# A change to a kernel

A Trainium2 kernel in raw Bass. Each change is traced through the code before it is run; then its result is given, and at the end why.

## The inputs

From the reference program:

~~~python
kernel_name = 'mk_conv_seq_d2_conv_nhwc256_r4_bc0e19'
~~~

The reference program's inputs, by name, type and shape:

~~~text
x: float32 [16, 56, 56, 64]
L0_conv_gamma: float32 [64]
L0_conv_beta: float32 [64]
L1_conv_n1_g: float32 [64]
L1_conv_n1_b: float32 [64]
L1_conv_n2_g: float32 [64]
L1_conv_n2_b: float32 [64]
L1_conv_w1: float32 [2, 8, 8, 8]
L1_conv_b1: float32 [2, 8, 8]
L1_conv_w2: float32 [2, 8, 8, 8]
L1_conv_b2: float32 [2, 8, 8]
L1_conv_mw1: float32 [64, 256]
L1_conv_mb1: float32 [256]
L1_conv_mw2: float32 [256, 64]
L1_conv_mb2: float32 [64]
~~~

## The kernel

This version passes the check below. Parts that the changes do not touch are left out, as marked.

~~~python
from contextlib import ExitStack
import numpy as np
import concourse.bass as bass
from concourse import mybir
F32 = mybir.dt.float32
F32R = mybir.dt.float32r
I32 = mybir.dt.int32
ALU = mybir.AluOpType
ACT = mybir.ActivationFunctionType
AX_X = mybir.AxisListType.X
B, H, W, C = 16, 56, 56, 64
N_TOK = B * H * W
NB = 8
BS = C // NB
HID = 4 * C
KF = H // 2 + 1
PAIRS = B // 2
ROWS = 2 * H
FREE = W * C
WP = W // 2
CH = C // 2
KR = 2 * KF
KHP = (KF + 1) // 2
SPEC = KF * KF
EPS_COV, EPS_LN, LAM = 1e-3, 1e-5, 0.01
# ... lines 26 to 31 left out
BANK_X, BANK_M, BANK_HID = 0, 3, 4
# ... lines 33 to 42 left out
    B_READERS[L1 + _k] = ("dve",)
def b_done(who, k):
# ... lines 45 to 50 stand in the diff
    for k, b in enumerate(banks):
        out.append((last[b], k <= last[b] and b not in banks[:k]))
# ... lines 53 to 59 stand in the diff
for _s in range(SLICES):
    C_ORDER += [("hid", _s, m, v) for m in range(2) for v in range(2)]
# ... lines 62 to 70 left out
C_BANK = [BANK_HID + 2 * what[2] + what[3] if what[0] == "hid" else BANK_M for what in C_ORDER]
C_BEFORE = before_in_bank(C_BANK)
C_ACT_DONE = {what: n + 1 for n, what in enumerate(what for what in C_ORDER if what[0] != "out")}
# ... lines 74 to 81 stand in the diff
    at, out = 0, {}
    for name, n in cols.items():
# ... lines 84 to 86 left out
def build(nc, x, consts, params, out):
    c_at, c_n = offsets(CONST_COLS)
    p_at, p_n = offsets(PARAM_COLS)
    x_v = x.rearrange("(t b) h w c -> t (b h) (w c)", b=2)
    out_v = out.rearrange("(t b) h w c -> t (b h) (w c)", b=2)
    with ExitStack() as ctx:
        def sb(name, shape, dtype=F32):
            return ctx.enter_context(nc.sbuf_tensor(name, shape, dtype))
        def sem(name):
            return ctx.enter_context(nc.semaphore(name))
        cst = sb("cst", [128, c_n])
        prm = sb("prm", [128, p_n])
        def cc(name, rows=128):
            return cst[0:rows, c_at[name][0]:c_at[name][1]]
        def pp(name, rows=128):
            return prm[0:rows, p_at[name][0]:p_at[name][1]]
        ident = cc("ident")
        wy = sb("wy", [128, 128])
        w1s = sb("w1s", [128, 512])
        w2s = sb("w2s", [128, 256])
        mw1s = sb("mw1s", [128, HID])
        hbias = sb("hbias", [128, 2])
        b1_dc = sb("b1_dc", [128, 2])
        negm = sb("negm", [128, 1])
        CW = 130
        xin = sb("xin", [ROWS, FREE])
        ybuf = sb("ybuf", [ROWS, FREE])
# ... lines 114 to 117 left out
        xT = sb("xT", [128, WP * ROWS])
# ... lines 119 to 124 left out
        oslice = sb("oslice", [ROWS, 2, SW * C])
        layer2 = sb("layer2", [128, L2_BUFS, 512])
        clamped = sb("clamped", [128, L2_BUFS, 512])
# ... lines 128 to 150 stand in the diff
        mult = sb("mult", [C, 2])
# ... lines 152 to 169 stand in the diff
        norm1_step = sem("norm1_step")
        r_begun, h0_scaled, p_first, h_scaled = sem("r_begun"), sem("h0_scaled"), sem("p_first"), sem("h_scaled")
        shrunk, y_ready = sem("shrunk"), sem("y_ready")
        h_ready, r_ready = sem("h_ready"), sem("r_ready")
        n2_ready = sem("n2_ready")
        stored = [sem("stored0"), sem("stored1")]
        bank = [psum[:, j, :] for j in range(8)]
# ... lines 177 to 185 left out
        h_tok = h_nat.rearrange("p (j w h) -> p w j h", j=CH, h=2)
        def quarter(q, cols):
            return slice(q * WP // 4 * cols, (q + 1) * WP // 4 * cols)
        def bc(ap2, n):
            return ap2.unsqueeze(2).broadcast_to((ROWS, n, C))
        def row(name, n):
            return pp(name, ROWS).unsqueeze(1).broadcast_to((ROWS, n, C))
# ... lines 193 to 202 left out
        with nc.Block() as block:
            @block.sync
            def _(sp):
# ... lines 206 to 229 stand in the diff
                load(2)
                for i in range(1, PAIRS - 2):
                    sp.wait_ge(pe_a, (i + 1) * A_CHUNKS + 7)
# ... lines 233 to 238 left out
                sp.wait_ge(stored[0], 16 * 4 * PAIRS)
                sp.wait_ge(stored[1], 16 * 3 * PAIRS)
            @block.gpsimd
# ... lines 242 to 248 stand in the diff
                nc.gpsimd.memset(u_r[:], 0.0).then_inc(s_ones, 1)
                y4 = ybuf[:].rearrange("p (w j h) -> p w j h", j=CH, h=2)
                r4 = [t.rearrange("p (w j h) -> p w j h", j=CH, h=2) for t in rf]
                def scale_and_bias(i):
# ... lines 253 to 255 left out
                    pool.wait_ge(norm1_step, 4 * i + 4)
                    nc.gpsimd.tensor_tensor(h4, h4, g, ALU.mult).then_inc(h_scaled, 1)
                    pool.wait_ge(h_scaled, i)
                    nc.gpsimd.tensor_tensor(h4, h4, b, ALU.add).then_inc(h_ready, 1)
                def first_residual():
                    h4 = h_nat.rearrange("p (j w h) -> p j w h", j=CH, h=2)
                    y3, r3 = (t.rearrange("p (w c) -> p w c", c=C) for t in (ybuf[:], rf[0]))
                    pool.wait_ge(norm1_step, 4)
                    nc.gpsimd.tensor_tensor(r3, y3, row("b1", W), ALU.add).then_inc(r_begun, 1)
                    pool.wait_ge(pe_b, S2)
                    nc.gpsimd.tensor_tensor(h4, h4, pp("g1", ROWS).rearrange("p (j h) -> p j h", h=2).unsqueeze(2)
                                            .broadcast_to((ROWS, CH, W, 2)), ALU.mult).then_inc(h0_scaled, 1)
                    pool.wait_ge(r_begun, 1)
                    pool.wait_ge(h0_scaled, 1)
                    nc.gpsimd.tensor_tensor(r4[0], r4[0], h_tok, ALU.add).then_inc(r_ready, 1)
                def residual(i):
                    pool.wait_ge(h_ready, i)
                    for k in range(2):
# ... lines 274 to 276 left out
                        nc.gpsimd.tensor_tensor(r4[i % 2][:, ws], h_tok[:, ws], y4[:, ws], ALU.add).then_inc(r_ready, 1)
# ... lines 278 to 285 left out
                pool.wait_ge(s_prm, 16)
# ... lines 287 to 296 left out
            def _(dve):
# ... lines 298 to 303 left out
                def covariance_and_factor():
                    count = [0]
                    def link(ins, wait=True):
                        ins.then_inc(s_dve, 1)
                        count[0] += 1
                        if wait:
                            dve.wait_ge(s_dve, count[0])
                    dve.wait_ge(s_pilot, 1)
                    nc.vector.tensor_copy(pilot[:], pil).then_inc(s_pilot_sb, 1)
                    dve.wait_ge(s_pilot_sb, 1)
                    dve.wait_ge(s_ones, 3)
# ... lines 315 to 321 stand in the diff
                    def centre(t):
                        dve.wait_ge(s_x[t % 4], 16 * (t // 4) + (0 if t % 4 == 0 else 16))
                        if t >= 2:
                            dve.wait_ge(s_gram, t - 1)
                        centred(t, slice(0, WP * CW), slice(0, FREE)).then_inc(s_cent, 1)
                    for q in range(4):
# ... lines 328 to 373 stand in the diff
                            link(nc.vector.scalar_tensor_tensor(
                                ahead_v[:, k % 2:k % 2 + 1], row_k[:, 1:2], inv, cc("minus", C)[:, k:k + 1],
                                ALU.mult, ALU.mult), wait=False)
                        link(nc.vector.scalar_tensor_tensor(
                            mult[:, k % 2:k % 2 + 1], now[:, k:k + 1], inv, cc("below", C)[:, k:k + 1],
                            ALU.mult, ALU.mult))
# ... lines 380 to 405 stand in the diff
                        last = nc.vector.bn_stats(stats[:, w, :], src[:, w * C:(w + 1) * C])
                    return last
                def mean_rstd(i, ln, half=None):
                    count = [1]
                    ws = slice(0, W) if half is None else slice(WP * half, WP * half + WP)
                    def link(ins):
                        ins.then_inc(ln_step[ln], 1)
                        count[0] += 1
                        return count[0]
# ... lines 415 to 418 left out
                    mean, dev, var, rstd, t = (small[:, 5 * ln + j, ws] for j in range(5))
# ... lines 420 to 435 left out
                    return t[:, k * WP * C:(k + 1) * WP * C].rearrange("p (w c) -> p w c", c=C)
                def multiply_rstd(i, k):
# ... lines 438 to 444 stand in the diff
                            last.then_inc(ln_step[0], 1)
                def ln1_subtract(i, k):
                    ws = slice(k * WP, (k + 1) * WP)
                    if i == 1 and k == 0:
                        dve.wait_ge(r_ready, 1)
                    nc.vector.tensor_tensor(h_tok[:, ws], ybuf[:].rearrange("p (w j h) -> p w j h", j=CH, h=2)[:, ws],
                                            small[:, 0, ws].unsqueeze(2).unsqueeze(2).broadcast_to((ROWS, WP, CH, 2)),
                                            ALU.subtract).then_inc(norm1_step, 1)
                def ln1_rstd(i, k):
                    dve.wait_ge(norm1_step, norm_count(i, 2 * k + 1))
                    nc.vector.tensor_tensor(half_h(k), half_h(k),
                                            small[:, 3, k * WP:(k + 1) * WP].unsqueeze(1).unsqueeze(3).broadcast_to((ROWS, CH, WP, 2)),
                                            ALU.mult).then_inc(norm1_step, 1)
                def ln2(i):
                    mean_rstd(i, 1)
                    if i < PAIRS - 2:
                        ev_whiten(i + 2, [0])
                    for k in range(2):
                        multiply_rstd(i, k)
# ... lines 464 to 477 stand in the diff
                        for dst, src, bias in layer_1_parts(k):
                            last = nc.vector.tensor_scalar(dst, src, bias, 0.0, ALU.add, ALU.max)
                        last.then_inc(b_dve, 1)
                def ev_layer_2(i, cs):
                    for c in cs:
# ... lines 483 to 487 left out
                        nc.vector.tensor_tensor(
# ... lines 489 to 491 left out
                            ALU.add).then_inc(b_dve, 1)
# ... lines 493 to 506 left out
                def ev_inv_h(i, ks):
                    for k in ks:
# ... lines 509 to 513 left out
                        nc.vector.tensor_tensor(r, bank[B_BANK[FIN + k]][0:ROWS, 0:7 * C].rearrange("p (j w) -> p w j", w=WP),
                                                r, ALU.add).then_inc(b_dve, 1)
# ... lines 516 to 520 left out
                def step(i, ahead, behind):
# ... lines 522 to 531 left out
                    if behind:
# ... lines 533 to 536 left out
                            ln2_stats(i - 1, k)
# ... lines 538 to 543 stand in the diff
                           lambda: ev_layer_2(i, [2]), lambda: (ev_layer_2(i, [3]), next_(ln1_stats, [2])))
# ... lines 545 to 557 left out
                def last_mlp(i):
# ... lines 559 to 568 left out
                    for s in range(1, SLICES):
# ... lines 570 to 583 stand in the diff
                for i in range(1, PAIRS - 1):
                    step(i, True, True)
                step(PAIRS - 1, False, True)
                last_mlp(PAIRS - 1)
            @block.tensor
            def _(pe):
                def covariance():
# ... lines 591 to 624 stand in the diff
                        rows = elim[:, j % 2, k:k + C + 1]
                        pe.wait_ge(s_dve, DV_COV + 4 * j)
                        one = nc.tensor.matmul(rowk_ps[k % 2], ident[0:C, k:k + 1].broadcast_to((C, C)), rows,
                                               start=True, stop=(k == 0))
                        if k > 0:
                            pe.wait_ge(s_dve, DV_COV + 4 * j + 2)
# ... lines 631 to 638 stand in the diff
                    j, earlier = B_BEFORE[k]
# ... lines 640 to 650 left out
                def free_c(i, k):
# ... lines 652 to 659 left out
                        pe.wait_ge(c_act, i * C_ACT + C_ACT_DONE[C_ORDER[j]])
# ... lines 661 to 691 stand in the diff
                        pe.wait_ge(norm1_step, 4)
# ... lines 693 to 704 left out
                def dft_w(i):
                    pe.wait_ge(b_act, i * B_ACT + b_done("act", S2 - 1))
                    for k in range(8):
                        t = free_b(i, S2 + k)
                        for j in range(min(4, KF - 4 * k)):
                            last = nc.tensor.matmul(t[:, j * 4 * KF:(j + 1) * 4 * KF], u_r[0:ROWS, (4 * k + j) * 128:(4 * k + j + 1) * 128],
# ... lines 711 to 716 stand in the diff
                        a, z = L1_PARTS[part]
# ... lines 718 to 725 left out
                                    one.then_inc(pe_b, 1)
# ... lines 727 to 733 stand in the diff
                        for r in range(2):
                            last = nc.tensor.matmul(t[C * r:C * r + C, j * C:j * C + C], o_g[:, at:at + C],
                                                    w2s[:, 128 * half + C * r:128 * half + C * r + C],
# ... lines 737 to 743 left out
                            last = nc.tensor.matmul(t[:, j * 112:j * 112 + 112], y_v[:, 4 * k + j, :], cc("invw"),
                                                    start=True, stop=True)
# ... lines 746 to 754 left out
                            one = nc.tensor.matmul(t[d][0:ROWS, 0:7 * C], cc("invh")[rows, ROWS * m:ROWS * m + ROWS], g[rows],
                                                   start=(m == 0), stop=(m == 1))
# ... lines 757 to 803 left out
                def step(i, ahead, ahead2, behind):
# ... lines 805 to 822 left out
                    dft_w(i)
# ... lines 824 to 829 stand in the diff
                    pe.wait_ge(b_dve, i * B_DVE + b_done("dve", L2 - 1))
# ... lines 831 to 853 left out
                    if behind:
# ... lines 855 to 860 stand in the diff
                transpose_x(1, range(7))
                step(0, True, True, False)
                for i in range(1, PAIRS - 2):
# ... lines 864 to 872 left out
                turn_out(PAIRS - 1, SLICES - 1)
            @block.scalar
            def _(act):
# ... lines 876 to 882 stand in the diff
                        if i > 1 and k == 2:
# ... lines 884 to 888 left out
                def scaled_dft_w(k, n):
                    t = bank[B_BANK[S2 + k]][:, 0:n * 4 * KF].rearrange("p (k s h w) -> p s h k w", s=2, h=2, w=KF)
                    for h in range(2):
                        last = nc.scalar.activation(p_v[:, :, h, 4 * k:4 * k + n, :], t[:, :, h], ACT.Identity,
                                                    scale=pp("g1c")[:, h:h + 1])
                        if k == 0:
                            last.then_inc(p_first, 1)
                    if k == 0:
                        act.wait_ge(p_first, 2)
                        for h in range(2):
                            last = nc.scalar.activation(p_v[:, 0, h, 0, 0:1], t[:, 0, h, 0, 0:1], ACT.Identity,
                                                        bias=b1_dc[:, h:h + 1], scale=pp("g1c")[:, h:h + 1])
                    last.then_inc(b_act, 1)
                def ev_dft_w(i):
                    for k in range(8):
# ... lines 904 to 909 left out
                        nc.scalar.copy(p_v[:, :, :, 4 * k:4 * k + n, :].rearrange("p s h k w -> p (s h) k w"), t).then_inc(b_act, 1)
# ... lines 911 to 926 left out
                def gelu(i, s, m):
                    for v in range(2):
                        k = C_AT["hid", s, m, v]
                        act.wait_ge(pe_c, i * C_CHUNKS + k + 1)
                        nc.scalar.activation(hid[:, s % 2, m, v, :], bank[C_BANK[k]][:, 0:4 * ROWS], ACT.Gelu,
                                             bias=hbias[:, m:m + 1]).then_inc(c_act, 1)
                def ev_mlp_t(i, s):
                    k = C_AT["mlp", s]
                    act.wait_ge(pe_c, i * C_CHUNKS + k + 1)
                    nc.scalar.activation(mlp_t[:], bank[C_BANK[k]][:, 0:4 * ROWS], ACT.Identity,
                                         bias=pp("mb2")).then_inc(c_act, 1)
# ... lines 938 to 948 left out
                def step(i, ahead2, behind):
# ... lines 950 to 969 left out
                    slice_(3, first_inv_w)
# ... lines 971 to 983 stand in the diff
                step(PAIRS - 1, False, True)
                ev_mlp_t(PAIRS - 2, SLICES - 1)
                ev_n2(PAIRS - 1, 0)
                for s in range(SLICES):
                    mlp(PAIRS - 1, s, lambda j: None)
# ... lines 989 to 995 stand in the diff
    c = np.zeros((128, n), np.float32)
# ... lines 997 to 1001 left out
    f1 = np.zeros((2, H, KF, 2, 2))
# ... lines 1003 to 1006 left out
    f2 = np.zeros((W, 2, 2, 2, KF))
# ... lines 1008 to 1045 left out
def layout(i):
# ... lines 1047 to 1054 left out
    G = CH // BS
    w1 = i["L1_conv_w1"].reshape(2, 2, G, BS, BS)
    w2 = i["L1_conv_w2"].reshape(2, 2, G, BS, BS)
# ... lines 1058 to 1070 left out
    put("mw1", np.tile(mix(i["L1_conv_mw1"]), (2, 1)))
# ... lines 1072 to 1082 left out
    b1c = np.zeros((2, 2, CH, 2), np.float32)
# ... lines 1084 to 1086 left out
    put("g2", np.tile(mix(i["L1_conv_n2_g"]), 2).reshape(128, 1))
# ... lines 1088 to 1104 left out
~~~

## The check

Each version is built for the chip and then run in the instruction-level simulator with its race detector on. The run must end, and the outputs must be finite and agree with the reference within bounds. A version can fail by a data race, a semaphore race, a deadlock, NaN or inf, wrong values, a read of memory that it has not written, or a refusal by the build. The simulator fills memory that was never written with NaN and refuses most reads of bytes that still belong to an earlier tile.

## Change 1, to the kernel above

~~~diff
--- before.py
+++ after.py
@@ -45,6 +45,10 @@
     return sum(who in readers for readers in B_READERS[:k + 1])
 B_ACT, B_DVE = (b_done(who, B_CHUNKS - 1) for who in ("act", "dve"))
 X_BESIDE = {1: [[0], [], [1], []], 2: [[2], [], [3], []], 3: [[4], [5], [6], []]}
+def x_bank(i, k):
+    if i == 0:
+        return 5 + k % 2
+    return BANK_M if i == 1 and k % 2 == 1 else BANK_X
 def before_in_bank(banks):
     last = {b: k for k, b in enumerate(banks)}
     out = []
@@ -53,7 +57,10 @@
         last[b] = k
     return out
 B_BANK = [(1, 2, 4, 5, 6, 7)[k % 6] if k < L2 else 1 + k % 2 for k in range(B_CHUNKS)]
-FIRST_WHITEN = (0, 1, 2, 3, 0, 1, 2)
+FIRST_WHITEN = (0, 1, 2, 3, 4, 5, 6)
+Y0_DVE = 40
+WIDE = 4
+ORDER = (4, 0, 1, 2, 3, 5, 6, 7)
 WHITEN = (BANK_X,) * 5 + (1, 2)
 B_BEFORE = before_in_bank(B_BANK)
 C_ORDER = [("n2", 0)]
@@ -74,8 +81,8 @@
 C_ACT, C_DVE = len(C_ACT_DONE), SLICES
 def out_done(s):
     return s + 1
-CONST_COLS = {"f1": 2 * KR, "f2": 4 * KF, "invw": 112, "invh": 2 * ROWS, "mask1": 256, "mask2": 128,
-              "below": C, "minus": C, "ident": 128}
+CONST_COLS = {"ident": 128, "below": C, "minus": C, "f1": 2 * KR, "f2": 4 * KF, "invw": 112, "invh": 2 * ROWS,
+              "mask1": 256, "mask2": 128}
 PARAM_COLS = {"w1": 512, "w2": 256, "mw1": HID, "mw2": 2 * C, "beta": C, "g1": C, "b1": C, "mb2": 1,
               "fb2": 128, "gamma": 1, "g2": 1, "b2": 1, "fb1": 2, "mb1": 2, "g1c": 2, "b1c": 2}
 def offsets(cols):
@@ -128,23 +135,29 @@
         stats = sb("stats", [ROWS, W, 6])
         small = sb("small", [ROWS, 10, W])
         psum = ctx.enter_context(nc.psum_tensor("psum", [128, 8, 512], F32))
-        s_cst, s_prm, s_x = sem("s_cst"), sem("s_prm"), [sem(f"s_x{j}") for j in range(4)]
+        s_ident, s_cst, s_prm, s_x = sem("s_ident"), sem("s_cst"), sem("s_prm"), [sem(f"s_x{j}") for j in range(4)]
         s_ones, s_pilot, s_pilot_sb = sem("s_ones"), sem("s_pilot"), sem("s_pilot_sb")
         s_cent, s_gram = sem("s_cent"), sem("s_gram")
         s_first, s_cent_part = [sem(f"s_first{q}") for q in range(4)], sem("s_cent_part")
+        s_last = [sem(f"s_last{q}") for q in range(4)]
         s_dve, s_pe = sem("s_dve"), sem("s_pe")
-        gram = psum[:, 0, 0:CW]
-        pil = psum[:, 1, 0:C]
-        row_ps = psum[0:1, 2, 0:C]
-        outer_ps = psum[0:C, 3, 0:C]
-        mcol_ps = psum[:, 4, 0:1]
+        s_negm, s_mw1, s_b1, s_beta, x0_ready, s_mlp_ps, s_mlp, s_masked = (sem(n) for n in ("s_negm", "s_mw1", "s_b1", "s_beta", "x0_ready", "s_mlp_ps", "s_mlp", "s_masked"))
+        h0_shift, h0_sub = sem("h0_shift"), sem("h0_sub")
+        gram = psum[:, 7, 0:CW]
+        pil = psum[:, 6, 0:C]
+        row_ps = psum[0:1, 6, 64:64 + C]
+        outer_ps = psum[0:C, 7, 256:256 + C]
+        mcol_ps = psum[:, 7, 320:321]
         rowk_ps = [psum[0:C, 5 + j, 0:C + 1] for j in range(2)]
         wt_ps = psum[0:C, 7, 0:C]
-        hb_ps = psum[:, 4, 8:10]
-        mwm_ps = psum[:, 4, 128:128 + HID]
+        hb_ps = psum[:, BANK_M, 0:2]
+        mwm_ps = psum[:, BANK_M, 128:128 + HID]
         pilot = sb("pilot", [128, C])
         pilot_w = sb("pilot_w", [ROWS, 128])
-        gtmp = sb("gtmp", [C, C + 2])
+        gtmp = sb("gtmp", [C, C + 1])
+        eps_i = sb("eps_i", [C, C])
+        one_row = sb("one_row", [1, ROWS])
+        beta_row = sb("beta_row", [1, C])
         elim = sb("elim", [C, 2, 2 * C])
         ahead_v = sb("ahead_v", [C, 2])
         pivot_inv = sb("pivot_inv", [C, 2])
@@ -152,18 +165,19 @@
         rowd = sb("rowd", [1, 4 * C])
         scol = sb("scol", [C, 4])
         ediag = sb("ediag", [C, C])
-        DV_WEIGHTS = 8
-        DV_MEAN = DV_WEIGHTS + 11
-        DV_COV = DV_MEAN + 1
-        DV_DIAG = DV_COV + 4 * (C - 1) - 1 + 3
+        DV_IDENT = 3
+        DV_GRAM = DV_IDENT + 3
+        DV_ROW = DV_GRAM + 1
+        DV_NEG = DV_ROW + 2
+        DV_COV = DV_NEG + 2
+        DV_ELIM = DV_COV + 4 * (C - 1) - 1
+        DV_DIAG = DV_ELIM + 3
         DV_W = DV_DIAG + 1 + 3 * 3 + 2
         DV_WY = DV_W + 2
-        DV_ALL = DV_WY + 2
-        PE_MEAN, PE_HB = 3, 5
         xbuf = [xin, ybuf, fbuf, n2]
         cent = [hbuf, rbuf]
         x_in, pe_a, pe_b, pe_c = sem("x_in"), sem("pe_a"), sem("pe_b"), sem("pe_c")
-        a_act, a_dve = sem("a_act"), sem("a_dve")
+        a_act, whitened = sem("a_act"), sem("whitened")
         b_act, b_dve = sem("b_act"), sem("b_dve")
         c_act, c_dve = sem("c_act"), sem("c_dve")
         ln_step = [sem("ln1_step"), sem("ln2_step")]
@@ -206,24 +220,28 @@
                 def load_for_covariance():
                     for q in range(4):
                         sp.dma_start(xin[:, quarter(q, 2 * C)], x_v[0][:, quarter(q, 2 * C)]).then_inc(s_first[q], 16)
-                    for t in range(1, PAIRS):
+                    sp.dma_start(beta_row[:], params[0:1, p_at["beta"][0]:p_at["beta"][1]]).then_inc(s_beta, 16)
+                    for t in range(1, PAIRS - 1):
                         if t >= 4:
                             sp.wait_ge(s_cent, t - 3)
                         sp.dma_start(xbuf[t % 4][:], x_v[t]).then_inc(s_x[t % 4], 16)
-                        if t == 2:
-                            sp.dma_start(cst[:], consts).then_inc(s_cst, 16)
                         if t == 3:
-                            sp.dma_start(prm[:], params).then_inc(s_prm, 16)
+                            sp.dma_start(cst[:, 0:c_at["f1"][0]], consts[:, 0:c_at["f1"][0]]).then_inc(s_ident, 16)
+                    sp.wait_ge(s_cent, PAIRS - 4)
+                    for q in range(4):
+                        cols = quarter(q, 2 * C)
+                        sp.dma_start(xbuf[3][:, cols], x_v[PAIRS - 1][:, cols]).then_inc(s_last[q], 16)
+                    sp.wait_ge(s_gram, PAIRS)
+                    sp.dma_start(prm[:], params).then_inc(s_prm, 16)
+                    sp.dma_start(cst[:, c_at["f1"][0]:c_n], consts[:, c_at["f1"][0]:c_n]).then_inc(s_cst, 16)
                 def load(p):
-                    src = x_v[p]
+                    src = x_v[ORDER[p]]
                     sp.dma_start(xin[:], src).then_inc(x_in, 16)
                 def store(p, s):
                     sp.wait_ge(c_dve, p * C_DVE + out_done(s))
-                    o = out_v[p]
+                    o = out_v[ORDER[p]]
                     sp.dma_start(o[:, s * SW * C:(s + 1) * SW * C], oslice[:, s % 2, :]).then_inc(stored[s % 2], 16)
                 load_for_covariance()
-                sp.wait_ge(s_cent, PAIRS - 3)
-                load(0)
                 sp.wait_ge(pe_a, 7)
                 load(1)
                 sp.wait_ge(pe_a, A_CHUNKS + 7)
@@ -242,7 +260,8 @@
             def _(pool):
                 nc.gpsimd.memset(pilot_w[:], 1.0 / ROWS).then_inc(s_ones, 1)
                 for t in cent:
-                    nc.gpsimd.memset(t[:].rearrange("p (w k) -> p w k", k=CW)[:, :, 2 * C:CW], 1.0).then_inc(s_ones, 1)
+                    nc.gpsimd.memset(t[:].rearrange("p (w k) -> p w k", k=CW)[:, :, 0:CW:CW - 1], 1.0).then_inc(s_ones, 1)
+                nc.gpsimd.memset(one_row[:], 1.0).then_inc(s_ones, 1)
                 nc.gpsimd.memset(wy[:], 0.0).then_inc(s_ones, 1)
                 nc.gpsimd.memset(o_g[:], 0.0).then_inc(s_ones, 1)
                 nc.gpsimd.memset(p_y[:], 0.0).then_inc(s_ones, 1)
@@ -315,7 +334,7 @@
                     def centred(t, cols_out, cols_in):
                         n = (cols_in.stop - cols_in.start) // (2 * C)
                         return nc.vector.tensor_tensor(
-                            cent[t % 2][:, cols_out].rearrange("p (w k) -> p w k", k=CW)[:, :, 0:2 * C].rearrange("p w (t c) -> p w t c", t=2),
+                            cent[t % 2][:, cols_out].rearrange("p (w k) -> p w k", k=CW)[:, :, 1:1 + 2 * C].rearrange("p w (t c) -> p w t c", t=2),
                             xbuf[t % 4][:, cols_in].rearrange("p (w t c) -> p w t c", t=2, c=C),
                             pilot[0:ROWS, :].unsqueeze(1).unsqueeze(1).broadcast_to((ROWS, n, 2, C)),
                             ALU.subtract)
@@ -328,46 +347,38 @@
                         if q > 0:
                             dve.wait_ge(s_first[q], 16)
                         centred(0, quarter(q, CW), quarter(q, 2 * C)).then_inc(s_cent_part if q < 3 else s_cent, 1)
-                    for t in range(1, PAIRS):
+                    for t in range(1, PAIRS - 1):
                         centre(t)
-                    dve.wait_ge(s_cst, 16)
-                    dve.wait_ge(s_prm, 16)
-                    for s in range(2):
-                        for h in range(2):
-                            cols = slice(256 * s + 128 * h, 256 * s + 128 * h + 128)
-                            link(nc.vector.tensor_tensor(w1s[:, cols], pp("w1")[:, cols],
-                                                         cc("mask1")[:, 128 * s:128 * s + 128], ALU.mult))
-                    for h in range(2):
-                        link(nc.vector.tensor_tensor(w2s[:, 128 * h:128 * h + 128],
-                                                     pp("w2")[:, 128 * h:128 * h + 128], cc("mask2"), ALU.mult))
-                    link(nc.vector.tensor_scalar(b1_dc[:], pp("b1c"), float(W), None, ALU.mult))
-                    link(nc.vector.tensor_scalar(mw1s[:], pp("mw1"), pp("g2"), None, ALU.mult))
-                    assert count[0] == DV_WEIGHTS
+                    dve.wait_ge(s_ident, 16)
+                    link(nc.vector.tensor_copy(elim[:, 0, C:2 * C], ident[0:C, 0:C]), wait=False)
+                    link(nc.vector.tensor_copy(elim[:, 1, C:2 * C], ident[0:C, 0:C]), wait=False)
+                    link(nc.vector.tensor_scalar(eps_i[:], ident[0:C, 0:C], EPS_COV, None, ALU.mult))
+                    assert count[0] == DV_IDENT
+                    dve.wait_ge(s_gram, PAIRS - 2)
+                    for q in range(4):
+                        dve.wait_ge(s_last[q], 16)
+                        centred(PAIRS - 1, quarter(q, CW), quarter(q, 2 * C)).then_inc(s_cent_part if q < 3 else s_cent, 1)
                     dve.wait_ge(s_gram, PAIRS)
-                    link(nc.vector.tensor_copy(gtmp[:], gram[C:2 * C, C:CW]))
-                    link(nc.vector.tensor_tensor(gtmp[:, 0:C], gram[0:C, 0:C], gtmp[:, 0:C], ALU.add))
-                    link(nc.vector.tensor_tensor(gtmp[:, C:C + 1], gram[0:C, 2 * C:2 * C + 1], gtmp[:, C:C + 1], ALU.add))
+                    link(nc.vector.tensor_copy(gtmp[:], gram[C:2 * C, C + 1:CW]))
+                    link(nc.vector.tensor_tensor(gtmp[:, C:C + 1], gram[0:C, 0:1], gtmp[:, C:C + 1], ALU.add), wait=False)
+                    link(nc.vector.tensor_tensor(gtmp[:, 0:C], gram[0:C, 1:C + 1], gtmp[:, 0:C], ALU.add))
+                    assert count[0] == DV_GRAM
                     dve.wait_ge(s_pe, 1)
                     link(nc.vector.tensor_scalar(rowd[:, 0:C], row_ps, 1.0 / N_TOK, None, ALU.mult))
+                    assert count[0] == DV_ROW
                     link(nc.vector.scalar_tensor_tensor(
                         rowd[:, 2 * C:3 * C], pilot[0:1, :], -1.0, rowd[:, 0:C], ALU.mult, ALU.subtract))
-                    link(nc.vector.tensor_copy(rowd[:, 3 * C:4 * C], rowd[:, 2 * C:3 * C]))
+                    link(nc.vector.tensor_copy(rowd[:, 3 * C:4 * C], rowd[:, 2 * C:3 * C]), wait=False)
+                    assert count[0] == DV_NEG
                     dve.wait_ge(s_pe, 2)
                     link(nc.vector.scalar_tensor_tensor(
                         gtmp[:, 0:C], outer_ps, -float(N_TOK), gtmp[:, 0:C], ALU.mult, ALU.add))
-                    link(nc.vector.tensor_scalar(
-                        gtmp[:, 0:C], gtmp[:, 0:C], 1.0 / (N_TOK - 1.0), 1.0 - EPS_COV, ALU.mult, ALU.mult))
-                    link(nc.vector.tensor_copy(elim[:, 0, C:2 * C], ident[0:C, 0:C]))
-                    link(nc.vector.tensor_copy(elim[:, 1, C:2 * C], ident[0:C, 0:C]))
-                    dve.wait_ge(s_pe, PE_MEAN)
-                    link(nc.vector.tensor_copy(negm[:], mcol_ps))
-                    assert count[0] == DV_MEAN
                     link(nc.vector.scalar_tensor_tensor(
-                        elim[:, 0, 0:C], ident[0:C, 0:C], EPS_COV, gtmp[:, 0:C], ALU.mult, ALU.add))
+                        elim[:, 0, 0:C], gtmp[:, 0:C], (1.0 - EPS_COV) / (N_TOK - 1.0), eps_i[:], ALU.mult, ALU.add))
                     assert count[0] == DV_COV
                     for k in range(C - 1):
                         now, row_k = elim[:, k % 2, :], rowk_ps[k % 2]
-                        dve.wait_ge(s_pe, PE_HB + k + 1)
+                        dve.wait_ge(s_pe, 2 + k + 1)
                         inv = pivot_inv[:, k % 2:k % 2 + 1]
                         link(nc.vector.reciprocal(inv, row_k[:, 0:1]))
                         if k < C - 2:
@@ -380,26 +391,38 @@
                         link(nc.vector.scalar_tensor_tensor(
                             elim[:, (k + 1) % 2, k + 1:k + 1 + C], row_k[:, 1:C + 1], mult[:, k % 2:k % 2 + 1],
                             now[:, k + 1:k + 1 + C], ALU.mult, ALU.add), wait=False)
-                    dve.wait_ge(s_dve, count[0])
+                    assert count[0] == DV_ELIM
+                    dve.wait_ge(s_dve, DV_ELIM)
                     for j in range(2):
                         link(nc.vector.tensor_tensor(ediag[:, j::2], elim[:, j, j:C:2], ident[0:C, j:C:2], ALU.mult))
                     link(nc.vector.reduce_sum(scol[:, 1:2], ediag[:], AX_X))
                     assert count[0] == DV_DIAG
                     rsqrt_newton(scol[:, 2:3], scol[:, 1:2], scol[:, 0:1], link)
+                    dve.wait_ge(s_prm, 16)
                     link(nc.vector.tensor_tensor(scol[:, 3:4], scol[:, 2:3], pp("gamma", C), ALU.mult))
                     link(nc.vector.tensor_scalar(ediag[:], elim[:, (C - 1) % 2, C:2 * C], scol[:, 3:4], None, ALU.mult))
                     assert count[0] == DV_W
-                    dve.wait_ge(s_pe, PE_HB + C - 1 + 1)
+                    dve.wait_ge(s_pe, 2 + C - 1 + 1)
                     dve.wait_ge(s_ones, MEMSETS)
                     for v in range(2):
                         link(nc.vector.tensor_copy(
                             wy[C * v:C * v + C, C * v:C * v + C].rearrange("p (j h) -> p h j", h=2),
                             wt_ps.rearrange("p (h j) -> p h j", h=2)))
                     assert count[0] == DV_WY
-                    dve.wait_ge(s_pe, PE_HB)
-                    link(nc.vector.tensor_tensor(hbias[:], hb_ps, pp("mb1"), ALU.add))
-                    link(nc.vector.scalar_tensor_tensor(mw1s[:], mwm_ps, -float(ROWS) / C, mw1s[:], ALU.mult, ALU.add))
-                    assert count[0] == DV_ALL
+                def folded_weights():
+                    dve.wait_ge(s_mlp_ps, 2)
+                    nc.vector.tensor_tensor(hbias[:], hb_ps, pp("mb1"), ALU.add).then_inc(s_mlp, 1)
+                    nc.vector.scalar_tensor_tensor(mw1s[:], mwm_ps, -float(ROWS) / C, mw1s[:], ALU.mult, ALU.add).then_inc(s_mlp, 1)
+                def masked_weights():
+                    dve.wait_ge(s_cst, 16)
+                    for s in range(2):
+                        for h in range(2):
+                            cols = slice(256 * s + 128 * h, 256 * s + 128 * h + 128)
+                            nc.vector.tensor_tensor(w1s[:, cols], pp("w1")[:, cols], cc("mask1")[:, 128 * s:128 * s + 128],
+                                                    ALU.mult).then_inc(s_masked, 1)
+                    for h in range(2):
+                        nc.vector.tensor_tensor(w2s[:, 128 * h:128 * h + 128], pp("w2")[:, 128 * h:128 * h + 128], cc("mask2"),
+                                                ALU.mult).then_inc(s_masked, 1)
                 LN_LINKS = (17, 15)
                 def stat_w(src, ws):
                     for w in ws:
@@ -438,7 +461,7 @@
                     nc.vector.tensor_tensor(half_w(n2, k), half_w(rf[i % 2], k), bc(small[:, 8, k * WP:(k + 1) * WP], WP),
                                             ALU.mult).then_inc(n2_ready, 1)
                 def ln1_stats(i, parts):
-                    dve.wait_ge(a_dve, (i + 1) * 7)
+                    dve.wait_ge(whitened, (i + 1) * 7)
                     for q in parts:
                         last = stat_w(ybuf, range(7 * q, 7 * q + 7))
                         if q == 7:
@@ -464,14 +487,14 @@
                 def ev_whiten(i, ks):
                     if i == 1:
                         dve.wait_ge(r_begun, 1)
-                    elif i > 1:
+                    else:
                         dve.wait_ge(r_ready, 2 * i - 1)
                     for k in ks:
                         dve.wait_ge(pe_a, i * A_CHUNKS + 7 + k + 1)
                         nc.vector.tensor_tensor(
                             ybuf[:, k * 512:(k + 1) * 512].rearrange("p (w c) -> p w c", c=C),
-                            bank[(WHITEN if i > 0 else FIRST_WHITEN)[k]][0:ROWS, :].rearrange("p (w c) -> p w c", c=C),
-                            row("beta", 8), ALU.add).then_inc(a_dve, 1)
+                            bank[WHITEN[k]][0:ROWS, :].rearrange("p (w c) -> p w c", c=C),
+                            row("beta", 8), ALU.add).then_inc(whitened, 1)
                 def ev_layer_1(i):
                     for k in L1_DVE:
                         dve.wait_ge(pe_b, i * B_CHUNKS + L1 + k + 1)
@@ -538,6 +561,8 @@
                         ln2(i - 1)
                     next_(ev_whiten, [1] if behind else [0, 1])
                     ev_layer_1(i)
+                    if i == 0:
+                        folded_weights()
                     slice_(0, lambda: next_(ev_whiten, [2, 3, 4]), lambda: next_(ev_whiten, [5]),
                            lambda: next_(ev_whiten, [6]), lambda: next_(ln1_stats, [0]))
                     slice_(1, lambda: ev_layer_2(i, [0]), lambda: (ev_layer_2(i, [1]), next_(ln1_stats, [1])),
@@ -570,14 +595,19 @@
                         ev_mlp(i, s)
                 def first_h():
                     for k in range(7):
-                        ev_whiten(0, [k])
-                        dve.wait_ge(a_dve, k + 1)
+                        dve.wait_ge(whitened, k + 1)
                         last = stat_w(ybuf, range(8 * k, 8 * k + 8))
                     last.then_inc(ln_step[0], 1)
                     mean_rstd(0, 0)
-                    for k in range(2):
-                        ln1_subtract(0, k)
-                        ln1_rstd(0, k)
+                    late, early = slice(Y0_DVE, W), slice(0, Y0_DVE)
+                    nc.vector.scalar_tensor_tensor(small[:, 4, late], small[:, 0, late], -1.0, small[:, 3, late],
+                                                   ALU.mult, ALU.mult).then_inc(h0_shift, 1)
+                    y4 = ybuf[:].rearrange("p (w j h) -> p w j h", j=CH, h=2)
+                    mean, rstd = (small[:, j, early].unsqueeze(2).unsqueeze(2).broadcast_to((ROWS, Y0_DVE, CH, 2)) for j in (0, 3))
+                    nc.vector.tensor_tensor(h_tok[:, early], y4[:, early], mean, ALU.subtract).then_inc(h0_sub, 1)
+                    dve.wait_ge(h0_sub, 1)
+                    nc.vector.tensor_tensor(h_tok[:, early], h_tok[:, early], rstd, ALU.mult).then_inc(norm1_step, 2)
+                    masked_weights()
                 covariance_and_factor()
                 first_h()
                 step(0, True, False)
@@ -591,34 +621,52 @@
                     pe.wait_ge(s_ones, 1)
                     pe.wait_ge(s_first[0], 16)
                     nc.tensor.matmul(pil, pilot_w[:], xin[:, 0:C], start=True, stop=True).then_inc(s_pilot, 1)
-                    def gram_tile(j, count, first_tile):
+                    def gram_tile(t):
                         for w in range(WP):
-                            if first_tile and w % 7 == 0 and w < 21:
-                                pe.wait_ge(s_cent_part, w // 7 + 1)
-                            if w == (21 if first_tile else 0):
-                                pe.wait_ge(s_cent, count)
-                            last = nc.tensor.matmul(gram, cent[j][:, w * CW:w * CW + 2 * C], cent[j][:, w * CW:w * CW + CW],
-                                                    start=(first_tile and w == 0), stop=False, skip_group_check=True)
+                            if t in (0, PAIRS - 1) and w % 7 == 0 and w < 21:
+                                pe.wait_ge(s_cent_part, w // 7 + (1 if t == 0 else 4))
+                            if w == (21 if t in (0, PAIRS - 1) else 0):
+                                pe.wait_ge(s_cent, t + 1)
+                            pair = cent[t % 2][:, w * CW:w * CW + CW]
+                            if t < WIDE:
+                                last = nc.tensor.matmul(gram, pair[:, 1:1 + 2 * C], pair, start=(t == 0 and w == 0), stop=False,
+                                                        skip_group_check=True)
+                                continue
+                            for v in range(2):
+                                cols = slice(v * (C + 1), (v + 1) * (C + 1))
+                                last = nc.tensor.matmul(gram[C * v:C * v + C, cols], pair[:, 1 + C * v:1 + C * v + C], pair[:, cols],
+                                                        start=False, stop=False, skip_group_check=True)
                         last.then_inc(s_gram, 1)
-                    gram_tile(0, 1, True)
-                    gram_tile(1, 2, False)
-                    for i in range(1, PAIRS // 2):
-                        for j in range(2):
-                            gram_tile(j, 2 * i + 1 + j, False)
-                    pe.wait_ge(s_cst, 16)
-                    pe.wait_ge(s_dve, DV_WEIGHTS + 3)
+                    for t in range(PAIRS):
+                        gram_tile(t)
+                        if t == 0:
+                            pe.wait_ge(s_beta, 16)
+                            pe.wait_ge(s_ones, MEMSETS)
+                            for k in range(5):
+                                beta_rows(k)
+                        if 4 <= t < PAIRS - 1:
+                            transpose_x(0, ((0, 1, 2), (3, 4), (5, 6))[t - 4])
+                    pe.wait_ge(s_ident, 16)
+                    pe.wait_ge(a_act, 7)
+                    pe.wait_ge(s_dve, DV_GRAM - 1)
                     nc.tensor.matmul(row_ps, gtmp[:, C:C + 1], ident[0:C, 0:C], start=True, stop=True).then_inc(s_pe, 1)
-                    pe.wait_ge(s_dve, DV_WEIGHTS + 4)
+                    pe.wait_ge(s_dve, DV_ROW)
                     nc.tensor.matmul(outer_ps, rowd[:, 0:C], rowd[:, 0:C], start=True, stop=True).then_inc(s_pe, 1)
-                    pe.wait_ge(s_dve, DV_WEIGHTS + 6)
-                    nc.tensor.matmul(mcol_ps, rowd[:, 2 * C:4 * C], ident[0:1, 0:1], start=True, stop=True).then_inc(s_pe, 1)
-                    pe.wait_ge(s_prm, 16)
-                    pe.wait_ge(s_dve, DV_MEAN)
+                def mean_column():
+                    pe.wait_ge(s_dve, DV_COV)
+                    nc.tensor.matmul(mcol_ps, rowd[:, 2 * C:4 * C], ident[0:1, 0:1], start=True, stop=True).then_inc(s_negm, 1)
+                def beta_rows(k):
+                    nc.tensor.matmul(bank[FIRST_WHITEN[k]][0:ROWS, :], one_row[:],
+                                     beta_row[:].unsqueeze(1).broadcast_to((1, 8, C)), start=True, stop=False,
+                                     skip_group_check=True)
+                def folded_weights():
+                    pe.wait_ge(s_mw1, 1)
+                    pe.wait_ge(a_act, 2 * 7)
                     for m in range(2):
                         last = nc.tensor.matmul(hb_ps[:, m:m + 1], pp("mw1", C)[:, HH * m:HH * m + HH], pp("b2", C),
                                                 start=True, stop=True)
-                    last.then_inc(s_pe, 1)
-                    nc.tensor.matmul(mwm_ps, pilot_w[0:C, :], mw1s[0:C, :], start=True, stop=True).then_inc(s_pe, 1)
+                    last.then_inc(s_mlp_ps, 1)
+                    nc.tensor.matmul(mwm_ps, pilot_w[0:C, :], mw1s[0:C, :], start=True, stop=True).then_inc(s_mlp_ps, 1)
                 def factor():
                     for k in range(C - 1):
                         j = max(k - 1, 0)
@@ -631,8 +679,11 @@
                             one = nc.tensor.matmul(rowk_ps[k % 2], ahead_v[:, j % 2:j % 2 + 1].broadcast_to((C, C)),
                                                    rows, start=False, stop=True)
                         one.then_inc(s_pe, 1)
-                        if k % 2 == 0 and 8 <= k < 8 + 2 * 7:
-                            transpose_x(0, [(k - 8) // 2])
+                        if k == 0:
+                            mean_column()
+                    pe.wait_ge(s_dve, DV_ELIM)
+                    for k in (5, 6):
+                        beta_rows(k)
                     pe.wait_ge(s_dve, DV_W)
                     nc.tensor.transpose(wt_ps, ediag[:], ident[0:C, 0:C]).then_inc(s_pe, 1)
                 def free_b(i, k):
@@ -661,31 +712,35 @@
                     return bank[C_BANK[k]]
                 def transpose_x(i, ks):
                     if 0 in ks:
-                        pe.wait_ge(x_in, 16 * i + 16)
+                        pe.wait_ge(*((x_in, 16 * i) if i > 0 else (s_x[0], 16)))
                     for k in ks:
-                        if k > 0:
+                        if i == 0:
+                            if k == 1:
+                                pe.wait_ge(s_pilot_sb, 1)
+                            if k > 1:
+                                pe.wait_ge(a_act, k - 1)
+                        elif i == 1:
+                            pe.wait_ge(*((whitened, 1 + 3 * k) if k < 2 else (a_act, 7 + k - 1)))
+                        elif k > 0:
                             pe.wait_ge(a_act, i * 7 + k)
-                        elif i > 0:
-                            pe.wait_ge(a_dve, (i - 1) * 7 + 5)
-                        t = bank[BANK_X]
+                        elif i > 1:
+                            pe.wait_ge(whitened, (i - 1) * 7 + 5)
+                        t = bank[x_bank(i, k)]
                         for j in range(4):
                             w = 4 * k + j
                             last = nc.tensor.transpose(t[:, j * ROWS:(j + 1) * ROWS], xin[:, w * 128:w * 128 + 128],
                                                        ident[0:ROWS, 0:ROWS])
                         last.then_inc(pe_a, 1)
                 def whiten(i, ks):
-                    pe.wait_ge(a_act, i * 7 + 7)
+                    pe.wait_ge(*((a_act, i * 7 + 7) if i > 0 else (x0_ready, 1)))
                     for k in ks:
-                        if i == 0:
-                            if k >= 4:
-                                pe.wait_ge(a_dve, k - 3)
-                        elif 0 < k < 5:
-                            pe.wait_ge(a_dve, i * 7 + k)
+                        if i > 0 and 0 < k < 5:
+                            pe.wait_ge(whitened, i * 7 + k)
                         t = bank[(WHITEN if i > 0 else FIRST_WHITEN)[k]]
                         for j in range(4):
                             w = 4 * k + j
                             last = nc.tensor.matmul(t[0:ROWS, j * 128:(j + 1) * 128], xT[:, w * ROWS:(w + 1) * ROWS],
-                                                    wy[:], start=True, stop=True)
+                                                    wy[:], start=(i > 0), stop=True, skip_group_check=(i == 0))
                         last.then_inc(pe_a, 1)
                 def dft_h(i):
                     if i == 0:
@@ -711,6 +766,8 @@
                                                     cc("f2", ROWS), start=True, stop=True)
                         last.then_inc(pe_b, 1)
                 def layer_1(i):
+                    if i == 0:
+                        pe.wait_ge(s_masked, 6)
                     for k in range(0, 8, 2):
                         part, half = k // 4, k // 2 % 2
                         pe.wait_ge(b_act, i * B_ACT + b_done("act", S2 + 3 if part == 0 else L1 - 1))
@@ -727,7 +784,7 @@
                 def layer_2(i, c):
                     half, k = c // 4, c % 4
                     if c < 2 and i < PAIRS - 1:
-                        pe.wait_ge(a_dve, (i + 1) * 7 + 6 + c)
+                        pe.wait_ge(whitened, (i + 1) * 7 + 6 + c)
                     t = free_b(i, L2 + c)
                     for j in range(L2_KH[k]):
                         at = (half * KF + 8 * k + j) * KR
@@ -824,6 +881,8 @@
                     if ahead:
                         whiten(i + 1, [1])
                     layer_1(i)
+                    if i == 0:
+                        folded_weights()
                     if ahead:
                         whiten(i + 1, [2])
                     pe.wait_ge(b_act, i * B_ACT + b_done("act", L2 - 1))
@@ -855,6 +914,8 @@
                         turn_out(i - 1, 5)
                 covariance()
                 factor()
+                pe.wait_ge(s_cst, 16)
+                pe.wait_ge(s_prm, 16)
                 pe.wait_ge(s_dve, DV_WY)
                 pe.wait_ge(s_ones, MEMSETS)
                 whiten(0, range(7))
@@ -876,7 +937,7 @@
                 def ev_x(i, ks):
                     for k in ks:
                         act.wait_ge(pe_a, i * A_CHUNKS + k + 1)
-                        nc.scalar.activation(xT[:, k * 4 * ROWS:(k + 1) * 4 * ROWS], bank[BANK_X][:, 0:4 * ROWS],
+                        nc.scalar.activation(xT[:, k * 4 * ROWS:(k + 1) * 4 * ROWS], bank[x_bank(i, k)][:, 0:4 * ROWS],
                                              ACT.Identity, bias=negm[:]).then_inc(a_act, 1)
                 def ev_dft_h(i):
                     for k in range(8):
@@ -971,13 +1032,31 @@
                     slice_(4, lambda j: ev_inv_w(i, [4 + j]))
                     slice_(5, lambda j: None)
                     slice_(6, lambda j: None)
-                act.wait_ge(s_dve, DV_MEAN)
+                for k in range(7):
+                    act.wait_ge(pe_a, k + 1)
+                    nc.scalar.copy(xT[:, k * 4 * ROWS:(k + 1) * 4 * ROWS], bank[x_bank(0, k)][:, 0:4 * ROWS]).then_inc(a_act, 1)
+                act.wait_ge(s_negm, 1)
+                nc.scalar.copy(negm[:], mcol_ps).then_inc(s_negm, 1)
+                act.wait_ge(s_negm, 2)
+                act.wait_ge(a_act, 7)
+                nc.scalar.activation(xT[:], xT[:], ACT.Identity, bias=negm[:]).then_inc(x0_ready, 1)
+                act.wait_ge(s_prm, 16)
+                nc.scalar.activation(mw1s[:], pp("mw1"), ACT.Identity, scale=pp("g2")).then_inc(s_mw1, 1)
+                nc.scalar.activation(b1_dc[:], pp("b1c"), ACT.Identity, scale=float(W)).then_inc(s_b1, 1)
                 act.wait_ge(s_ones, MEMSETS)
-                act.wait_ge(s_prm, 16)
-                ev_x(0, range(7))
+                act.wait_ge(s_b1, 1)
+                for k in range(7):
+                    act.wait_ge(pe_a, 7 + k + 1)
+                    nc.scalar.copy(ybuf[:, k * 512:(k + 1) * 512], bank[FIRST_WHITEN[k]][0:ROWS, :]).then_inc(whitened, 1)
                 ev_x(1, range(7))
+                act.wait_ge(h0_shift, 1)
+                act.wait_ge(whitened, 7)
+                for w in range(Y0_DVE, W):
+                    last = nc.scalar.activation(h_tok[:, w], ybuf[:, w * C:(w + 1) * C].rearrange("p (j h) -> p j h", h=2),
+                                                ACT.Identity, bias=small[:, 4, w:w + 1], scale=small[:, 3, w:w + 1])
+                last.then_inc(norm1_step, 2)
                 step(0, True, False)
-                act.wait_ge(s_dve, DV_ALL)
+                act.wait_ge(s_mlp, 2)
                 for i in range(1, PAIRS - 2):
                     step(i, True, True)
                 step(PAIRS - 2, False, True)
@@ -989,7 +1068,7 @@
                 ev_mlp_t(PAIRS - 1, SLICES - 1)
 L2_KH = [8, 8, 8, KF - 24]
 L2_BUFS = 2
-MEMSETS = 7
+MEMSETS = 8
 L1_PARTS = [(0, 15), (15, KF)]
 def constants():
     at, n = offsets(CONST_COLS)
~~~

### Trace

1. Hunks in order.
 - `x_bank`, `FIRST_WHITEN`, `ORDER`: pair 4 goes first. Its transposes use banks 5/6, its whitening banks 0-6.
 - `CONST_COLS`: `ident`, `below`, `minus` first, so `cst` loads in two parts.
 - Declarations: new semaphores, `gram` in bank 7, `pil`/`row_ps` in bank 6, `outer_ps`/`mcol_ps`/`wt_ps` in bank 7, `hb_ps`/`mwm_ps` in bank 3. New `eps_i`, `one_row`, `beta_row`. `DV_*` recounted.
 - SP: `s_ident` at t=3, tile 7 in quarters, `prm` and the rest of `cst` after `s_gram`.
 - Pool: ones at columns 0 and 129, plus `one_row`.
 - DVE: quartered last tile, shorter covariance chain, `folded_weights`, `masked_weights`, `first_h` split at w=40.
 - PE: narrow grams from t=4, `beta_rows`, transposes inside the gram loop, `mean_column`.
 - ACT: raw x copies, `negm`, in-place shift of `xT`, whitening copies, late part of h. `MEMSETS = 8`.

2. Gram layout. Each 130-column group holds a 1, 64 values, 64 values, a 1. For t<4 the output is [128,130] from `pair[:, 1:1 + 2 * C]`. For t>=4, v=0 writes rows 0-63, columns 0-64, and v=1 writes rows 64-127, columns 65-129. The reads `gram[C:2 * C, C + 1:CW]`, `gram[0:C, 1:C + 1]` and `gram[0:C, 0:1]` stay inside those blocks. The first wide matmul starts the group, so later ones add. The sums agree.

3. Input tiles. Does tile 4 get the right counts? `s_x[0]` is raised only at t=4, because tile 0 uses `s_first`, and `centre(4)` waits 16*1+0 = 16. `centre(5)` waits 32 on `s_x[1]`. Tile 7 enters `xbuf[3]` after `s_cent` 4, once tile 3 is consumed. DVE writes `cent[1]` for it after `s_gram` 6, when gram 5 is done. PE then waits `s_cent_part` 4, 5, 6 and `s_cent` 8. These counts match.

4. DVE counts: IDENT 3, GRAM 6, ROW 7, NEG 9, COV 11. The row matmul waits 5, which is the `gtmp[:, C:C + 1]` sum. `s_pe` reaches 1 at row, 2 at outer, and 2+k+1 in the elimination, as the DVE waits say. Memsets: `pilot_w`, two `cent`, `one_row`, `wy`, `o_g`, `p_y`, `u_r` make 8.

5. `ident` now has an earlier reader. Who orders it? The writer is `sp.dma_start(cst[:, 0:c_at["f1"][0]], ...).then_inc(s_ident, 16)`, issued at t=3. PE runs `transpose_x(0, ((0, 1, 2), (3, 4), (5, 6))[t - 4])` at t=4, 5, 6, and each transpose reads `ident[0:ROWS, 0:ROWS]`. PE's `pe.wait_ge(s_ident, 16)` stands after the whole t loop.

6. Could another wait carry it? Before the t=4 transposes PE has waited on `s_ones` 8, `s_first[0]`, `s_cent_part` up to 3, `s_cent` up to 5, `s_beta` 16, `s_x[0]` 16. DVE's `dve.wait_ge(s_ident, 16)` follows `centre(6)`, so `s_cent` 5, and even 7 at t=6, says nothing of `s_ident`. The ACT copies wait only on `pe_a`. `s_pilot_sb` comes from the pilot copy, long before. None reaches `s_ident`.

7. Does `s_x[0]` at 16 cover it, since tile 4 is issued later on the same SP queue? The Trainium skill's page on DMA says completion is not FIFO per issuing engine and that a dependent access should wait on the first DMA's own semaphore. It also says a semaphore write lands after earlier writes of its SDMA engine. The shapes here, 128 and 112 partitions, both allow 16 engines, so on the chip the bytes would probably be there. That is a property of how the transfers split, not an edge between `s_ident` and the transposes. For a checker that goes by semaphores, the write to `cst` and PE's read of `ident` are unordered.

8. Banks at the start. `pil` is in bank 6, and transpose k=1 waits `s_pilot_sb`. Transpose k>1 waits `a_act` k-1, which frees the same bank of the pair. `row_ps` in bank 6 waits `a_act` 7. `beta_rows` 5 and 6 wait `DV_ELIM`, after the last DVE read of `rowk_ps`. These hold.

9. Bank 7: `mean_column` writes `mcol_ps` and raises `s_negm`, and ACT copies it to `negm`. PE later transposes into `wt_ps`, same bank and shared quadrants. Its waits are `DV_ELIM` and `DV_W`, both from DVE, whose chain never waits on ACT's copy. Columns differ (0-63 against 320). The skill's PSUM page counts different addresses of one bank and quadrant as a collision. About sixty elimination steps lie between, so an actual overlap is improbable, yet no wait orders the two.

10. First pair onwards. Whitening waits `x0_ready`; ACT's copies raise `whitened` 1..7. `transpose_x(1)` uses bank 0 after `whitened` 1, bank 3 after 4, then `a_act` 8 onwards. `ev_x(1)` rewrites `xT` only after `pe_a` 15, which follows the whitening matmuls. `load(1)` waits `pe_a` 7, after `s_cent` 7, so DVE has also finished with tile 4 in `xin`. It is the first `x_in` increment, and `16 * i` fits.

11. First h: DVE writes w<40, ACT w>=40 after `h0_shift` and `whitened` 7. Each adds 2 to `norm1_step`, which the printed readers await at 4. `small` and `ybuf` are rewritten only behind `r_begun`, which follows that 4. `folded_weights` waits `a_act` 14 before bank 3, and `masked_weights` reaches layer 1 through `s_masked` 6.

12. Weighing. Values, counts and slots trace through. The read of `ident` at t=4 has no wait tying it to `s_ident` and is met first; the bank 7 pair of step 9 comes later. Both are ordering faults. The forecast is a data race on `cst`, with some doubt, as a checker that orders DMAs of one queue would accept step 7.

Verdict before the run: it fails with a data race (chance of passing: 32 in 100).

### Result

The version failed with a data race.

~~~text
PsumBankConflict: PSUM bank conflict (core 0): PE WRITE(psum) and the earlier Activation READ(psum) both use PSUM bank 7, partitions 0-31, and nothing orders them: the earlier instruction is Activation instruction #8 and engine PE is only synchronized with Activation instructions through #7.
Prior Instruction I-8633 : ACT TensorCopy wait:S[s_negm]>=1 out=[dt.float32@negm_set:[[1, 128], [1, 1]]] in=[dt.float32@psum_set+3904:[[4096, 128], [1, 1]]]  update:S[s_negm]++1
Current Instruction I-4045 :  PE Matmult wait:S[s_dve]>=277 out=[dt.float32@psum_set+3584:[[4096, 64], [1, 64]]] in=[dt.float32@cst_set:[[1208, 64], [1, 64]], dt.float32@ediag_set:[[64, 64], [1, 64]]] start_tensor_calc=True stop_tensor_calc=True is_transpose=True tile_size=(64, 64) tile_position=(0, 0)  update:S[s_pe]++1
~~~

## Trying a fix

Step 9 found it: PE's `wt_ps` transpose (offset 3584, `s_dve` 277 = `DV_W`) lacks an order after ACT's `mcol_ps` read (3904), instruction #8. PE must await `s_negm` 2. Step 5's late `s_ident` wait is the same kind of slip, so it moves before the first transposes.

~~~diff
--- before.py
+++ after.py
@@ -646,6 +646,6 @@
                                 beta_rows(k)
                         if 4 <= t < PAIRS - 1:
+                            pe.wait_ge(s_ident, 16)
                             transpose_x(0, ((0, 1, 2), (3, 4), (5, 6))[t - 4])
-                    pe.wait_ge(s_ident, 16)
                     pe.wait_ge(a_act, 7)
                     pe.wait_ge(s_dve, DV_GRAM - 1)
@@ -686,4 +686,5 @@
                         beta_rows(k)
                     pe.wait_ge(s_dve, DV_W)
+                    pe.wait_ge(s_negm, 2)
                     nc.tensor.transpose(wt_ps, ediag[:], ident[0:C, 0:C]).then_inc(s_pe, 1)
                 def free_b(i, k):
~~~

`s_negm` reaches 2 only when ACT's copy is complete, so bank 7 is free for the transpose. That copy needs only `mean_column`, issued at k = 0, and the seven raw copies, so no cycle arises. SP issues the `s_ident` load at t = 3 without a PE wait beyond those present, so the moved wait cannot block. No count changes. The remaining risk is a later fault, in the first pair, that this message hid. Chance of passing: 82 in 100.

The patched version passed the check.

The pass confirms that waiting for `s_negm` 2 orders the bank 7 pair and adds no deadlock; the patched version was not run on a chip. This cures the fault. The moved `s_ident` wait was not tested alone: the first run reported nothing there, so the check does not prove it needed. The try's "the same kind of slip" is not borne out: for the `ident` load, unlike the bank 7 pair, PE already waited for the semaphore of a later DMA of the same queue, which covers the load if both transfers use all 16 engines, as step 7 reasons. No count or bank of the change is undone.

## Why change 1 failed

The Trainium skill's PSUM page gives the hazard: two engines that access one bank and quadrant at the same time collide even at disjoint columns; the check reports such a pair when, as here, nothing orders the two accesses. Before the change, `mcol_ps` lay in bank 4 and DVE copied it, inside the `s_dve` chain that PE awaited before the transpose. On a chip the harm is unclear: 62 further elimination steps lie between, so an overlap looks unlikely (not run).

The trace in hindsight. The trace ranked the unordered read of `ident` first, while step 9 found the reported pair and step 12 put it second.

Step 12's forecast of "a data race on `cst`" is false as to what the check reports: the failing run went past those transposes and stopped at the bank 7 pair. The checker accepted what step 7 called "unordered"; step 12's closing doubt allowed for that. On the chip the order of the `ident` load in the failing version rests on how the transfers split (not run); the patched version makes it explicit with the earlier `s_ident` wait.

Step 9's banks, waits and columns recount correctly.

To carry over. When a change moves a small PSUM result into a bank used again later and gives its read to another engine, check that the next writer in that bank and quadrant is ordered after that read, even if the columns differ.
